# A change to a kernel

A Trainium2 kernel in raw Bass. Each change is traced through the code before it is run; then its result is given, and at the end why.

## The inputs

The reference program's inputs, by name, type and shape:

~~~text
x: float32 [1250, 512]
src: int32 [40000]
dst: int32 [40000]
edge_attr_128: float32 [40000, 128]
edge_weight: float32 [40000]
L0_gnn_wc: float32 [512, 512]
L0_gnn_wn: float32 [512, 512]
L0_gnn_bias: float32 [512]
L1_gnn_Wq: float32 [2, 512, 512]
L1_gnn_bq: float32 [2, 512]
L1_gnn_Wk: float32 [2, 512, 512]
L1_gnn_Wv: float32 [2, 512, 512]
L1_gnn_Wo: float32 [2, 512, 512]
L1_gnn_bo: float32 [2, 512]
L1_gnn_W1: float32 [2, 256, 512]
L1_gnn_b1: float32 [2, 256]
L1_gnn_W2: float32 [2, 512, 256]
L1_gnn_b2: float32 [2, 512]
L1_gnn_g1: float32 [2, 512]
L1_gnn_beta1: float32 [2, 512]
L1_gnn_g2: float32 [2, 512]
L1_gnn_beta2: float32 [2, 512]
L1_gnn_ln_g: float32 [512]
L1_gnn_ln_b: float32 [512]
L2_gnn_W: float32 [512, 512]
L2_gnn_b: float32 [512]
L3_gnn_W_edge: float32 [128, 512]
L3_gnn_b_edge: float32 [512]
L3_gnn_eps: float32 []
L3_gnn_W1: float32 [512, 1024]
L3_gnn_b1: float32 [1024]
L3_gnn_g1: float32 [1024]
L3_gnn_be1: float32 [1024]
L3_gnn_W2: float32 [1024, 512]
L3_gnn_b2: float32 [512]
L3_gnn_g2: float32 [512]
L3_gnn_be2: float32 [512]
L3_gnn_gA: float32 [512]
L3_gnn_bA: float32 [512]
L3_gnn_M1: float32 [512, 1024]
L3_gnn_M2: float32 [1024, 512]
L3_gnn_gB: float32 [512]
L3_gnn_bB: float32 [512]
~~~

## The kernel

This version passes the check below. Parts that the changes do not touch are left out, as marked.

~~~python
import collections
import concourse.bass as bass
from concourse import mybir
F32 = mybir.dt.float32
F32R = mybir.dt.float32r
F16 = mybir.dt.float16
BF16 = mybir.dt.bfloat16
I32 = mybir.dt.int32
U32 = mybir.dt.uint32
U16 = mybir.dt.uint16
ALU = mybir.AluOpType
ACT = mybir.ActivationFunctionType
AX = mybir.AxisListType.X
P = 128
N = 1250
D = 512
E = 40000
NB = -(-N // P)
NP = NB * P
KC = D // P
EC = 320
EP = E // EC
assert EP * EC == E and EP <= P
GT = 4
GE = GT * P
REC = 4
# ... lines 27 to 30 left out
NG = (E + NB * (GE - 1)) // GE
NT = NG * GT
# ... lines 33 to 39 left out
LAYERS = 2
# ... lines 41 to 44 left out
ARENA, ARENA_END = 16512, 229344
NEVER = -2.0 ** 100
BOUND = 2.0 ** 64
class Steps:
    def __init__(self, nc, eng, sem):
        self.sem, self.eng, self.n = nc.alloc_semaphore(sem) if isinstance(sem, str) else sem, eng, 0
    def mark(self, ins):
        ins.then_inc(self.sem, 1)
        self.n += 1
        return self.n
    def then(self, ins):
        self.eng.wait_ge(self.sem, self.mark(ins))
class Region:
    times = collections.Counter()
    def __init__(self, nc, start, end):
        self.nc, self.at, self.end = nc, start, end
    def take(self, name, shape, dt):
        size = {F32: 4, F32R: 4, I32: 4, U32: 4, F16: 2, BF16: 2, U16: 2}[dt]
        for n in shape[1:]:
            size *= n
        Region.times[name] += 1
        again = f"_{Region.times[name]}" if Region.times[name] > 1 else ""
        t = self.nc.alloc_sbuf_tensor_at(name + again, shape, dt, offset=self.at)
        self.at += -(-size // 32) * 32
        assert self.at <= self.end, (name, self.at, self.end)
        return t
class Norm:
# ... lines 72 to 76 left out
    def stats(self, dve, me, b, *rows):
        for j, piece in enumerate(rows):
            me.mark(dve.bn_stats(self.pieces[:, b, j, :], piece))
        dve.wait_ge(me.sem, me.n)
        me.mark(dve.bn_aggr(self.mean_var[:, b, :], self.pieces[:, b, 0:len(rows), :]))
    def variance(self, dve, me, ready, first=0, end=None):
        dve.wait_ge(me.sem, me.n)
        dve.tensor_scalar(self.var[:, first:end], self.mean_var[:, first:end, 1], EPS, None, ALU.add).then_inc(ready, 1)
    def invert(self, dve, me, first=0, end=None):
# ... lines 86 to 91 left out
def gate(eng, sem, value, passed):
    eng.wait_ge(sem, value)
# ... lines 94 to 99 left out
def constants(pool, k, made):
# ... lines 101 to 121 left out
    pool.tensor_scalar(k.pad_rows[:], k.pad_rows[:], float(last_rows(NB - 1)), 1.0, ALU.is_ge, ALU.mult).then_inc(made, 1)
    pool.iota(k.row_of_each[:], pattern=[[1, P], [0, GT]], base=1, channel_multiplier=0,
              allow_small_or_imprecise_dtypes=True).then_inc(made, 1)
MOVED = (0, 1, 3)
PARTS_OF = (lambda k, high, low, c: k.rec[0:EP, c, 0:1], lambda k, high, low, c: k.rec[0:EP, c, 1:2], lambda k, high, low, c: k.rec[0:EP, c, 3:4],
# ... lines 127 to 133 stand in the diff
def updates_to(column):
    return column // UPDATE + 1
DENSE, FIRST_DENSE = 3, 4
def dense_behind(column):
    early, apart = SHOTS - 1, 7
    if column <= early:
        return FIRST_DENSE + column // 3 if column % 3 == 2 else None
    n = FIRST_DENSE + early // 3 + (column - early) // apart
    return n if (column - early) % apart == 0 and n <= 2 * NB else None
def scatter_edges(pool, first, edge_pos, rec, slots_dram, slots, scattered):
    for n, c in enumerate(range(first, EC)):
# ... lines 145 to 150 left out
def sort_edges(nc, k, a):
    S = nc.alloc_semaphore
# ... lines 153 to 163 left out
    r = Region(nc, k.beta_end, k.acc_end)
    prefix_at = r.at
    prefix = r.take("prefix", [P, NK3, EC], F32)
# ... lines 167 to 204 left out
    acc_c, acc_a = (m[:].rearrange("p b n -> p (b n)").rearrange("p (i n) -> p i n", n=512) for m in (k.acc_c, k.acc_a))
# ... lines 206 to 208 left out
    with nc.Block() as block:
        T, THROUGH, AHEAD, M, PAIRS, FROM = range(6)
        @block.sync
        def _(sp):
            sp.wait_ge(cleared, 4)
            sp.dma_start(dst_i[0:EP, :], a.dst.rearrange("(p c) -> p c", c=EC)).then_inc(loaded, 16)
            sp.dma_start(src_i[0:EP, :], a.src.rearrange("(p c) -> p c", c=EC)).then_inc(loaded, 16)
            sp.dma_start(ew_s[0:EP, :], a.edge_weight.rearrange("(p c) -> p c", c=EC)).then_inc(loaded, 16)
# ... lines 217 to 229 left out
            for u in range(2):
                sp.wait_ge(scattered[u], 16 * len([n for n in range(EC - PE_COLS) if n // 8 % 2 == u]))
# ... lines 232 to 236 left out
        def _(pool):
            constants(pool, k, made)
            pool.iota(k.rec[:, :, 3], pattern=[[1, EC]], base=0, channel_multiplier=0,
                      allow_small_or_imprecise_dtypes=True).then_inc(id_made, 1)
            pool.wait_ge(id_made, 1)
            pool.wait_ge(columns_made, 1)
            pool.tensor_scalar(k.rec[:, :, 3], k.rec[:, :, 3], id_col[:, 1:2], None, ALU.add).then_inc(id_made, 1)
            pool.wait_ge(w_high_made, 1)
            pool.tensor_tensor(ew_low[:], ew_s[:], ew_high[:].bitcast(F32), ALU.subtract).then_inc(w_low_made, 1)
            pool.wait_ge(id_made, 2)
            pool.wait_ge(rec_copied, 2)
            pool.wait_ge(pos_ready, 1)
            pool.wait_ge(prefilled, 16)
            scatter_edges(pool, PE_COLS, pos3, k.rec, k.slots3_dram, P * NT, scattered)
            for u in range(2):
                pool.wait_ge(scattered[u], 16 * len([n for n in range(EC - PE_COLS) if n // 8 % 2 == u]))
            pool.wait_ge(placed, 1)
            pool.memset(acc_c[:, CLEARED - BY_DVE_LAST - BY_POOL:CLEARED - BY_DVE_LAST, :], 0.0)
        @block.vector
        def _(dve):
# ... lines 257 to 286 left out
            dve.wait_ge(me.sem, me.n)
# ... lines 288 to 305 left out
            for b in range(NK3):
# ... lines 307 to 309 left out
                if b == 0:
                    dve.wait_ge(me.sem, dloc_made)
# ... lines 312 to 314 left out
                if b >= FIRST_SCANS:
                    for t in range(terms, min(terms + 2, b if b < NK3 - 1 else NK3)):
                        dve.wait_ge(me.sem, scanned[t])
                        dve.scalar_tensor_tensor(prefix[:, t, :], prefix[:, t, :], small[:, M, t:t + 1], is_in[:, t, :], ALU.add, ALU.mult).then_inc(terms_made, 1)
# ... lines 319 to 328 left out
            def column(c):
# ... lines 330 to 337 left out
                dve.tensor_scalar(row_hot[0:EP, u, :], k.node_row[0:EP, 0:NT], slot_tile[0:EP, c:c + 1], None, ALU.is_equal).then_inc(rows_hot, 1)
# ... lines 339 to 381 left out
            def pair_words():
# ... lines 383 to 386 left out
                me.mark(dve.scalar_tensor_tensor(k.words[:, 0:NPAIR // 2, 1], key_row[:], 512.0, turn_of(2, 2), ALU.mult, ALU.add))
                me.mark(dve.tensor_copy(k.words[:, NPAIR // 2, 0:1], ps_rows[:, 3, 0:1]))
# ... lines 389 to 394 left out
            me.mark(dve.memset(k.slot3_src[:, NT:NTX], 0.0))
            me.mark(dve.memset(k.slot3_dst[:, NT:NTX], 0.0))
            me.mark(dve.memset(k.slot_w0[:, NT:NTX], 0.0))
# ... lines 398 to 408 left out
            for q, part in enumerate(MOVED):
                dve.tensor_tensor(slots[:, :, part], ps_p[:, q, :], slots[:, :, part], ALU.add).then_inc(merged, 1)
            me.then(dve.tensor_tensor(pe_w[:], slots[:, :, 2], pe_w[:], ALU.add))
            dve.wait_ge(merged, len(MOVED))
            me.mark(dve.tensor_copy(dst_i3[:, 0, :], slots[:, :, 1]))
            me.then(dve.tensor_copy(k.slot_w0[:, 0:NT], pe_w[:]))
            me.mark(dve.tensor_scalar(dst_i3[:, 1, :], dst_i3[:, 0, :], 255, None, ALU.bitwise_and))
            me.then(dve.tensor_tensor(k.slot_w[:, 1, 0:NT], pe_w[:], k.slot_w0[:, 0:NT], ALU.subtract))
            me.mark(dve.tensor_copy(k.slot3_dst[:, 0:NT], dst_i3[:, 1, :]))
            me.mark(dve.tensor_copy(k.slot3_src[:, 0:NT], slots[:, :, 0]))
            me.then(dve.tensor_copy(slot_wb[:], k.slot_w[:, 1, 0:NT]))
            me.then(dve.tensor_copy(k.slot_w[:, 3, 0:NT], slot_wb[:]))
# ... lines 421 to 427 stand in the diff
                if n == 0:
                    pe.wait_ge(wn_loaded, 16)
                if n == NB:
# ... lines 431 to 483 left out
        def _(act):
# ... lines 485 to 500 left out
            for c in range(PE_COLS):
# ... lines 502 to 505 left out
                for q, part in BY_ACT[c % 2]:
                    last = act.activation(col_part[0:EP, u, q, :], col_hot[0:EP, u, :], ACT.Copy, scale=part(k, ew_high, ew_low, c))
# ... lines 508 to 512 left out
            act.wait_ge(placed, 1)
            act.copy(pe_w[:], ps_p[:, 3, :]).then_inc(high_copied, 1)
            for i in range(CLEARED - BY_DVE_LAST - BY_POOL):
                act.activation(acc_c[:, i, :], k.node_row[:, 0:512], ACT.Copy, scale=0.0)
# ... lines 517 to 522 stand in the diff
    weighted = S("hots_weighted")
    r = Region(nc, k.acc_end, ARENA_END)
    hot_src = r.take("hot_src", [P, 2, GT, C3 + 1], BF16)
    hot_dst, hot_first = r.take("hot_dst", [P, 2, P, GT], BF16), r.take("hot_first", [P, 2, P, GT], BF16)
# ... lines 527 to 533 stand in the diff
            def load(turn):
                dve.reg_load(held, words[0:1, bass.ds(turn, 1)])
            def word_held():
                return dve.snap(held, min_val=0, max_val=2 ** 31 - 1)
            def group_at(word, shift):
                return ((word >> shift) & 127).with_bounds(min_val=0, max_val=NG), ((word >> shift + 7) & 3).with_bounds(min_val=0, max_val=2)
            def build(g, u, group, third):
# ... lines 541 to 544 left out
                for j in range(GT):
                    if j == 2:
                        dve.wait_ge(hots_built, g * 2 + 1)
                        dve.tensor_tensor(hot_first[:, u], hot_dst[:, u], of_tiles(k.slot_w0), ALU.mult)
                    last = dve.tensor_scalar(hot_src[:, u, j, 0:C3], k.node_row[:, bass.ds(col, C3)], k.slot3_src[:, bass.ds(tile0 + j, 1)], None, ALU.is_equal)
                last.then_inc(hots_built, 1)
            def add(g, u, block_of, third, following=None):
                to = dve.snap(block_of * NP + third * C3)
                dve.wait_ge(added, g * 2 + 4)
                for c, acc in enumerate((acc_c, acc_a)):
# ... lines 555 to 557 left out
                    if c == 0 and following is not None:
                        load(following)
            def add_first(g, word):
                add(g, 0, (word >> 27).with_bounds(min_val=0, max_val=NB - 1), ((word >> 25) & 3).with_bounds(min_val=0, max_val=2))
            def add_second(g, word, following=None):
                add(g, 1, ((word >> 9) & 15).with_bounds(min_val=0, max_val=NB - 1), ((word >> 7) & 3).with_bounds(min_val=0, max_val=2), following)
# ... lines 564 to 578 left out
        def _(act):
            with act.Fori(0, NPAIR // 2) as i:
                for u in range(2):
                    g = i * 2 + u
                    act.wait_ge(chunk_done, g * 2 + 2)
                    tile0 = act.value_load(k.tile0[0:1, bass.ds(g, 1)], min_val=0, max_val=NT)
                    act.wait_ge(hots_built, g * 2 + 1)
                    for j in range(GT):
                        for q in range(2):
                            last = act.activation(hot_rest[:, u, j, q, :], hot_dst[:, u, :, j], ACT.Copy, scale=k.slot_w[:, 1 + q, bass.ds(tile0 + j, 1)])
                    last.then_inc(weighted, 1)
        @block.tensor
        def _(pe):
            pe.sem_inc(chunk_done, 4)
            with pe.Fori(0, NPAIR // 2) as i:
                for u in range(2):
                    g = i * 2 + u
                    pe.wait_ge(hots_built, g * 2 + 2)
                    for c in range(2):
                        pe.wait_ge(added, g * 2 + c + 1)
                        for j in range(GT):
                            m = pe.matmul(k.bank[:, 2 * u + c, 0:C3], (hot_dst, hot_first)[c][:, u, :, j], hot_src[:, u, j, 0:C3],
                                          start=(j == 0), stop=(c == 0 and j == GT - 1))
                        if c:
                            pe.wait_ge(weighted, g + 1)
                            for j in range(GT):
                                for q in range(2):
                                    m = pe.matmul(k.bank[:, 2 * u + c, 0:C3], hot_rest[:, u, j, q, :], hot_src[:, u, j, 0:C3],
                                                  start=False, stop=(j == GT - 1 and q == 1))
                        m.then_inc(chunk_done, 1)
class Features:
    def __init__(self, nc, k, a):
        S = nc.alloc_semaphore
# ... lines 612 to 617 left out
    def gather(self, pool, l):
# ... lines 619 to 626 left out
        pool.tensor_copy(ids[:], k.id_idx[:, first * GT:end * GT]).then_inc(self.staged, 1)
# ... lines 628 to 636 left out
            pool.dma_start(k.features_dram[g, :, :], rows[:, g % FRING, :]).then_inc(self.saved[g % FRING], 16)
        for u in range(FRING):
            gate(pool, self.saved[u], 16 * end // FRING, self.passed)
# ... lines 640 to 650 stand in the diff
    GAMMAS, COUNTED = 6, 2
# ... lines 652 to 674 stand in the diff
    y = k.alpha
    def high_of(s):
        return first_high[:] if s == 0 else count_high[:, s % 2]
    with nc.Block() as block:
        @block.gpsimd
        def _(pool):
# ... lines 681 to 689 stand in the diff
            for b in range(NB - len(low_late), NB):
                beta_rest(b)
            for s in range(NB):
                pool.wait_ge(high_made, s + 1)
                if s >= 2:
                    pool.wait_ge(gamma_done, s - 1)
                pool.tensor_tensor(count_low[:, s % 2], k.acc_c[:, :, s * P:(s + 1) * P], high_of(s).bitcast(F32), ALU.subtract).then_inc(low_made, 1)
        @block.tensor
        def _(pe):
# ... lines 699 to 704 left out
            for s in range(NB):
# ... lines 706 to 715 left out
                for b in range(NB):
                    if s == 0:
                        pe.wait_ge(beta_split, b + 1)
                    pe.matmul(to, high_of(s)[:, b, :], beta_low[b][:], start=False, stop=False)
# ... lines 720 to 722 left out
                m.then_inc(gamma_done, 1)
# ... lines 724 to 728 left out
            for b in range(NB):
                pe.wait_ge(x1_ready, b + 1)
                if b >= 4:
                    pe.wait_ge(x1t_copied, b - 3)
                for c in range(KC):
                    t = pe.transpose(k.bank[:, b % 4, c * P:(c + 1) * P], y[:, b, c * P:(c + 1) * P], k.ident[:])
                t.then_inc(x1t_done, 1)
        @block.scalar
        def _(act):
            def high(s):
                act.copy(high_of(s), k.acc_c[:, :, s * P:(s + 1) * P]).then_inc(high_made, 1)
            high(0)
            act.wait_ge(minus_made, 2)
            for s in range(NB):
                act.wait_ge(at_turned, s + 1)
                if s >= ROWS:
                    act.wait_ge(at_stored[s % ROWS], 16 * (s // ROWS))
                act.copy(at_rows[:, s % ROWS, 0:2 * 512].rearrange("p (b n) -> p b n", n=512), k.bank[:, 4 * (s % 2):4 * (s % 2) + 2, :])
                act.copy(at_rows[:, s % ROWS, 2 * 512:NP], k.bank[:, 4 * (s % 2) + 2, 0:NP - 2 * 512]).then_inc(at_copied, 1)
# ... lines 748 to 750 left out
            for s in range(NB):
                if s >= 2:
                    act.wait_ge(logs_masked, s - 1)
                act.activation(above[:, s % 2, :], k.acc_c[:, s, :], ACT.Relu, bias=minus_one[:]).then_inc(counts_above, 1)
                if s == 0:
                    for u in range(ROWS):
                        act.wait_ge(at_stored[u], 16 * len(range(u, NB, ROWS)))
                act.activation(k.log_counts[:, s, :], k.acc_c[:, s, :], ACT.Relu, bias=never[:], scale=NEVER).then_inc(absent, 1)
                act.wait_ge(counts_above, s + 1)
                act.activation(above[:, s % 2, :], above[:, s % 2, :], ACT.Ln, bias=1.0).then_inc(logs_made, 1)
                if s + 3 < NB:
                    act.wait_ge(gamma_done, s + 2)
# ... lines 763 to 765 left out
            act.sqrt(norm.dev[:], norm.var[:]).then_inc(dev_ready, 1)
            for b in range(NB):
                act.wait_ge(x1t_done, b + 1)
                act.copy(k.x1t[:, :, b * P:(b + 1) * P], k.bank[:, b % 4, :].rearrange("p (c n) -> p c n", c=KC)).then_inc(x1t_copied, 1)
        @block.vector
        def _(dve):
# ... lines 772 to 790 stand in the diff
            for b in range(2, NB):
                last = dve.tensor_tensor(of_source[:], of_source[:], k.acc_c[:, b, :], ALU.add)
                if b < NB - 1:
                    me.then(last)
            last.then_inc(sources_summed, 1)
            def log_counts(s):
                dve.wait_ge(logs_made, s + 1)
                dve.wait_ge(absent, s + 1)
                dve.tensor_tensor(k.log_counts[:, s, :], above[:, s % 2, :], k.log_counts[:, s, :], ALU.subtract).then_inc(logs_masked, 1)
            dve.wait_ge(sources_counted, 1)
            me.mark(dve.tensor_copy(inv[:, 0:NB - 1], k.bank[:, 7, 0:NB - 1]))
            me.then(dve.tensor_tensor(inv[:, NB - 1:NB], k.bank[:, 7, NB - 1:NB], k.pad_rows[:], ALU.add))
            me.then(dve.reciprocal(inv[:], inv[:]))
            for s in range(NB):
                log_counts(s)
                dve.wait_ge(gamma_done, s + 1)
                dve.scalar_tensor_tensor(y[:, s, :], k.bank[:, s % GAMMAS, :], inv[:, s:s + 1], y[:, s, :], ALU.mult, ALU.add).then_inc(y_done, 1)
                dve.wait_ge(y_done, s + 1)
                norm.stats(dve, me, s, y[:, s, :])
            norm.variance(dve, me, var_ready)
            dve.wait_ge(dev_ready, 1)
            norm.invert(dve, me)
            for b in range(NB):
                norm.apply(dve, b, y[:, b, :]).then_inc(x1_ready, 1)
            dve.wait_ge(logs_masked, NB)
        @block.sync
        def _(sp):
            for s in range(NB):
# ... lines 819 to 824 stand in the diff
            sp.wait_ge(x1_stored, 16 * NB)
def exact(pe, to, left, right, chunks, arrive=None):
    for n, c in enumerate(chunks):
        if arrive:
# ... lines 829 to 839 left out
def project(nc, k, a, l, at):
    S = at.sem
# ... lines 842 to 848 left out
    r = Region(nc, at.temps, k.tail - 4 * KC * NP)
# ... lines 850 to 853 left out
    rows_a = at.wq_rows
    w_a = Region(nc, at.wq_at + 4 * KC * D, k.tail - 4 * KC * NP).take("wqkv_a", [P, 2, KC, D], F32R)
    r = Region(nc, at.val_start, at.temps)
    rows_b, w_b = r.take("wqkv_rows_b", [P, KC, D], F32), r.take("wqkv_b", [P, 2, KC, D], F32R)
    whole = r.take("qk_whole", [P, 2, NP], F32)
    x = (x_high, x_low)
    rows, w_in = (rows_a, rows_b, rows_a), (w_b, w_a, w_a)
    at.tiles(at.temps, r_rows_a)
# ... lines 862 to 869 stand in the diff
                         (a.L1_gnn_b2, KC), (a.L1_gnn_g2, KC), (a.L1_gnn_beta2, KC)):
                sp.dma_start(at.vec_rows[row:row + n, :], v[bass.ds(l, 1), :].rearrange("l (c p) -> (l c) p", p=P)).then_inc(v_loaded, 16)
                row += n
            sp.wait_ge(w_turned, KC)
            at.load_w(sp, rows_a, 2)
            for n in range(2 * HP):
                sp.wait_ge(split, n + 1)
                sp.dma_start(k.qk_dram[2 * (n // HP), n % HP], high[:, n % 2, :].bitcast(F32)).then_inc(saved, 16)
                sp.dma_start(k.qk_dram[2 * (n // HP) + 1, n % HP], low[:, n % 2, :].bitcast(F32)).then_inc(saved, 16)
                sp.wait_ge(saved, 32 * (n + 1))
            sp.wait_ge(w_turned, 3 * KC)
            at.load_tiles(sp, 0)
# ... lines 882 to 946 left out
        def _(dve):
            me = Steps(nc, dve, at.sem("project_dve"))
# ... lines 949 to 962 left out
            dve.tensor_scalar(at.bq[:], at.vec[:, 0:KC], DH ** -0.5, None, ALU.mult).then_inc(bq_scaled, 1)
# ... lines 964 to 989 left out
def attend(nc, k, a, l, at, features):
    S = at.sem
# ... lines 992 to 1001 left out
    rest = r.take("pv_rest", [P, 2 * P], F32)
    bound = r.take("bound", [P, 4], F32)
    sums, inv = r.take("sums", [P, 2, NB, 2], F32), r.take("inv_s", [P, 2, NB, 2], F32)
# ... lines 1005 to 1022 left out
    with nc.Block() as block:
        @block.gpsimd
        def _(pool):
            features.gather(pool, l)
        @block.sync
        def _(sp):
            for h in range(1, H):
                if h >= 2:
                    sp.wait_ge(scored, place["scores", (h - 1) * NB - 1] + 1)
                at.load_tiles(sp, h)
            sp.wait_ge(half_done, 2 * HALF * (H - 1))
            at.load_wo(sp, 0)
        @block.tensor
        def _(pe):
# ... lines 1037 to 1077 left out
            following = iter(plan)
# ... lines 1079 to 1096 left out
        def _(act):
# ... lines 1098 to 1110 left out
            def copy_rest(m):
# ... lines 1112 to 1115 left out
                act.copy(rest[v0:v0 + DH, :], k.bank[s0:s0 + DH, 3, columns]).then_inc(rest_copied, 1)
# ... lines 1117 to 1128 left out
        def _(dve):
            me = Steps(nc, dve, at.sem("attend_dve"))
            def take(n):
                i = place["scores", n]
                dve.wait_ge(scored, i + 1)
                if n >= AHEAD:
                    dve.wait_ge(turned, 2 * (n - AHEAD) + 2)
                dve.tensor_tensor_reduce(out=thirds(p[:, n % AHEAD, :]), in0=k.bank[:, 0:3, 0:THIRD], in1=thirds(k.log_counts[:, n % NB, :]),
                                         scale=-1.0, scalar=-NEVER / 2, op0=ALU.add, op1=ALU.min, accum_out=bound[:, n % 4:n % 4 + 1]).then_inc(taken, 1)
# ... lines 1138 to 1142 left out
            def add(m):
                dve.wait_ge(rest_copied, m + 1)
                v0, _, rows, columns = batch_rows(m)
                dve.tensor_tensor(rows, k.bank[v0:v0 + DH, 3, columns], rest[v0:v0 + DH, :], ALU.add).then_inc(batch_added, 1)
            def invert(pair):
# ... lines 1148 to 1150 left out
                dve.tensor_copy(spread_inv(pair).rearrange("p b (u d) -> p b u d", u=2), inv[:, pair % 2].unsqueeze(3).to_broadcast([P, NB, 2, DH])).then_inc(inv_ready, 1)
            def divide(pair):
                dve.wait_ge(batch_added, 2 * HALF * (pair + 1))
                i = place["spread", pair]
                dve.wait_ge(scored, i + 1)
                rows = at.agg[:, pair, :]
                dve.tensor_tensor(rows, rows, flat[:, 0:NP], ALU.mult).then_inc(taken, 1)
            dve.memset(p[:, :, SCORES:NP], 0.0).then_inc(pads_zeroed, 1)
            following = iter(plan)
# ... lines 1160 to 1178 left out
def finish_layer(nc, k, a, l, at, following):
    S = at.sem
# ... lines 1181 to 1187 left out
    norm = Norm(nc, r, "bn", KC)
# ... lines 1189 to 1193 left out
    with nc.Block() as block:
        @block.sync
        def _(sp):
            for j in (1, 2):
                at.load_wo(sp, j)
            if following:
                following.load_w(sp, following.wq_rows, 0)
# ... lines 1201 to 1231 left out
        def _(act):
            def copies(first, end):
                for n, (j, c, o, to) in list(enumerate(turns))[first:end]:
                    act.wait_ge(w_turned, n + 1)
                    act.copy(to, k.bank[:, n % 2, 0:o * P]).then_inc(w_copied, 1)
            def root(turn, o):
                act.wait_ge(var_ready, turn * KC + o + 1)
                act.sqrt(norm.dev[:, o:o + 1], norm.var[:, o:o + 1]).then_inc(dev_ready, 1)
            copies(0, KC)
            for o in range(KC):
                root(0, o)
                if o == 0:
                    copies(KC, len(turns))
            for n in range(3 * FP):
                act.wait_ge(h_done, n + 1)
                c = WIDE[n % 3]
                act.activation(hid[:, n // 3, c:c + C3], k.bank[:, 2 + n % 4, 0:C3], ACT.Relu,
                               bias=at.vec[:, at.B1 + n // 3:at.B1 + n // 3 + 1]).then_inc(h_copied, 1)
            for o in range(KC):
                root(1, o)
        @block.vector
        def _(dve):
            me = Steps(nc, dve, at.sem("finish_dve"))
            def add_and_norm(done, added, bias, gain, beta, turn):
                def normalise(o):
# ... lines 1257 to 1261 left out
                    dve.tensor_scalar(k.x1t[:, o, 0:W3], k.x1t[:, o, 0:W3], scale[:, o:o + 1], shift[:, o:o + 1], ALU.mult, ALU.add).then_inc(x_ready, 1)
# ... lines 1263 to 1277 left out
def layer_state(nc, k, a, l):
    at = Names()
    def sem(name):
        return nc.alloc_semaphore(f"{name}_{l}")
    at.sem, at.l = sem, l
    at.BO, at.G1, at.BETA1, at.B1, at.B2, at.G2, at.BETA2, at.NV = 4, 8, 12, 16, 18, 22, 26, 30
    r = Region(nc, k.layers_start, k.tail - 4 * KC * NP)
    at.vec_rows = r.take("vec_rows", [at.NV, P], F32)
    at.vec = r.take("vec", [P, at.NV], F32)
    at.bq = r.take("bq8", [P, KC], F32)
    at.agg = Region(nc, r.at, k.tail).take("agg_t", [P, HP, NP], F32)
    at.agg_end = r.at + 4 * HP * NP
    at.val_start = r.at + 4 * NP
    r = Region(nc, at.val_start, k.tail - 4 * KC * NP)
    at.val = r.take("val", [P, H, NB, P], F32R)
    at.temps = r.at
    by_parity = at.val[:].rearrange("p (h u) b n -> p h u b n", u=2)
    at.val_high = lambda u: by_parity[:, :, u, :, u * DH:(u + 1) * DH]
    at.val_low = lambda u: by_parity[:, :, u, :, (1 - u) * DH:(2 - u) * DH]
    at.loaded = [[sem(f"tile{u}{j}_loaded") for j in range(6)] for u in range(2)]
    def tiles(start, low_start):
        r = Region(nc, start, low_start)
        at.keys, at.queries = r.take("keys", [P, 2, NP], F32R), r.take("queries", [P, 2, NP], F32R)
        at.tiles_end, at.low_tiles_start = r.at, low_start
        r = Region(nc, low_start, k.tail - 4 * KC * NP)
        at.queries_low = r.take("queries_low", [P, 2, NP], F32R)
        at.low_tiles_end = r.at
    def load_tiles(sp, h):
        u, pair = h % 2, h // 2
        rows = slice(DH * u, DH * (u + 1))
        for j, (to, kind) in enumerate(((at.keys[0:DH, u, :], 2), (at.keys[DH:P, u, :], 3),
# ... lines 1309 to 1311 left out
    at.tiles, at.load_tiles = tiles, load_tiles
    at.wo_loaded = [sem(f"wo12_loaded{j}") for j in range(3)]
    def wo_rows(start):
        r = Region(nc, at.agg_end, start)
        small = [r.take(f"wo12_rows{j}", [P, n, m], F32) for j, n, m in ((1, FF // P, D), (2, KC, FF))]
        r = Region(nc, start, k.tail - 4 * KC * NP)
        at.wo_rows = [r.take("wo12_rows0", [P, KC, D], F32)] + small
        at.wo_rows_end = r.at
# ... lines 1320 to 1322 left out
    at.wo_rows_at, at.load_wo = wo_rows, load_wo
    at.wq_at = at.temps + 2 * 4 * 2 * NP + 2 * 4 * KC * NP
    at.wq_rows = Region(nc, at.wq_at, k.tail - 4 * KC * NP).take("wqkv_rows_a", [P, KC, D], F32)
    at.w_loaded = [sem(f"wqkv_loaded{j}") for j in range(3)]
    def load_w(sp, rows, j):
        w = (a.L1_gnn_Wq, a.L1_gnn_Wk, a.L1_gnn_Wv)[j]
# ... lines 1329 to 1336 stand in the diff
        finish_layer(nc, k, a, l, at, states[l + 1] if l + 1 < LAYERS else None)
ERING = 4
def message_weights(nc, k):
    m = Names()
    S = nc.alloc_semaphore
    m.w_loaded, m.eps_loaded, m.got_e = S("we_loaded"), S("eps_loaded"), [S(f"got_e{u}") for u in range(ERING)]
    m.w_split, m.one_set, m.eps_added = S("we_split"), S("one_set"), S("eps_added")
    r = Region(nc, k.tail - 4 * KC * NP, k.tail)
# ... lines 1345 to 1348 left out
    m.one, m.one_eps = r.take("one", [P, 1], F32), r.take("one_eps", [P, 1], F32)
    m.features = k.features_dram.rearrange("g p n -> (g p) n")
    def load(sp, g, r):
        sp.dma_start(m.ea[:, r].rearrange("p j n -> p (j n)"),
                     m.features[bass.ds(g * P, P), :]).then_inc(m.got_e[r], 16)
    m.load = load
    return m
def layer2(nc, k, a, messages):
    S = nc.alloc_semaphore
# ... lines 1358 to 1367 left out
    r = Region(nc, k.x3_end, k.tail - 4 * KC * NP)
# ... lines 1369 to 1372 left out
    part = r.take("l2_part", [P, 2, D], F32)
# ... lines 1374 to 1383 left out
    with nc.Block() as block:
# ... lines 1385 to 1412 left out
        def _(pool):
            pool.wait_ge(rows_loaded[0], 16)
            for b in range(NB):
                for n, (first, _) in enumerate(BATCHES):
                    if b == first:
                        pool.wait_ge(x1_loaded[n], 16)
                pool.tensor_tensor(x[:, b, :], x[:, b, :], shift[:], ALU.add).then_inc(x1b_ready, 1)
            pool.wait_ge(rows_loaded[2], 16)
            for b in range(NB):
                pool.wait_ge(x2_ready, b + 1)
                pool.tensor_tensor(x[:, b, :], z[:, b, :], bias[:], ALU.add).then_inc(x2b_ready, 1)
            pool.wait_ge(rows_loaded[3], 16)
            for b in range(NB):
                pool.wait_ge(x3_ready, b + 1)
                pool.tensor_tensor(z[:, b, :], x[:, b, :], b_edge[:], ALU.add).then_inc(table_ready, 1)
# ... lines 1428 to 1511 left out
        def _(dve):
# ... lines 1513 to 1516 left out
            for n, (first, end) in enumerate(BATCHES):
# ... lines 1518 to 1535 left out
                dve.scalar_tensor_tensor(offset[:, first:end], norms[1].mean_var[:, first:end, 0], -1.0, norms[1].dev[:, first:end],
                                         ALU.mult, ALU.mult).then_inc(offset_ready, 1)
# ... lines 1538 to 1547 left out
            dve.tensor_scalar(messages.minus_r[:], k.ident[:], -1.0, None, ALU.mult).then_inc(messages.w_split, 1)
# ... lines 1549 to 1554 left out
            for n, (first, end) in enumerate(last_batches):
                for b in range(first, end):
# ... lines 1557 to 1560 left out
                    dve.tensor_tensor(part[:, b % 2, :], k.bank[:, 6 + b % 2, :], h[:, b, :], ALU.add).then_inc(y_done, 1)
# ... lines 1562 to 1577 left out
def edge_messages(nc, k, a, messages):
    S = nc.alloc_semaphore
# ... lines 1580 to 1585 left out
    ea, w_high, w_low, minus_r, one = messages.ea, messages.w_high, messages.w_low, messages.minus_r, messages.one
# ... lines 1587 to 1593 left out
    with nc.Block() as block:
        @block.sync
        def _(sp):
            for g in range(ERING, ERING + NG % ERING):
                sp.wait_ge(turned_e, g - ERING + 1)
                messages.load(sp, g, g % ERING)
            with sp.Fori(0, (NG - ERING) // ERING) as i:
                for v in range(ERING):
                    g = NG % ERING + ERING + v
                    sp.wait_ge(turned_e, i * ERING + g - ERING + 1)
                    messages.load(sp, i * ERING + g, g % ERING)
        @block.gpsimd
        def _(pool):
            for g in range(NG):
                for j in range(GT):
                    t = g * GT + j
                    if g >= XRING:
                        pool.wait_ge(added_x, 2 * GT + t - XRING * GT + 1)
                    pool.indirect_dma_start(out=xg[:, g % XRING, j, :], out_offset=None, in_=k.table_dram,
                                            in_offset=bass.IndirectOffsetOnAxis(ap=k.src_idx[:, t:t + 1], axis=0)).then_inc(got_x[g % XRING], 16)
# ... lines 1614 to 1666 left out
        def _(act):
# ... lines 1668 to 1677 left out
            def apart_from(g, u, j):
                act.activation(distance[:, u, j, :], k.row128f[:], ACT.Abs, bias=k.slot_dst[:, bass.ds(g * GT + j, 1)], scale=-1.0).then_inc(apart, 1)
# ... lines 1680 to 1713 left out
        def _(dve):
# ... lines 1715 to 1742 left out
            dve.tensor_scalar(agg, k.x3[:].rearrange("p b f -> p (b f)"), messages.one_eps[:], None, ALU.mult).then_inc(agg_added, 2)
# ... lines 1744 to 1755 left out
def widen(nc, k, a):
    S = nc.alloc_semaphore
# ... lines 1758 to 1768 left out
    norm = Norm(nc, r, "norm31", NB)
# ... lines 1770 to 1773 left out
    for n, (_, end) in enumerate(BATCHES):
# ... lines 1775 to 1778 left out
    with nc.Block() as block:
        @block.sync
        def _(sp):
            for c in range(KC):
                sp.dma_start(raw[:, c, :], a.L3_gnn_W1[c * P:(c + 1) * P, :]).then_inc(w_loaded[c], 16)
            for j, v in enumerate((a.L3_gnn_g1, a.L3_gnn_be1)):
                sp.dma_start(vec_rows[2 * KC * j:2 * KC * (j + 1), :], v.rearrange("(c p) -> c p", p=P)).then_inc(vec_loaded, 16)
            sp.dma_start(bias[:], row_of(a.L3_gnn_b1)).then_inc(bias_loaded, 16)
        @block.gpsimd
        def _(pool):
            for c in (0, 2):
                pool.wait_ge(w_high, c + 1)
                pool.tensor_tensor(w[:, 1, c, :], raw[:, c, :], w[:, 0, c, :].bitcast(F32), ALU.subtract).then_inc(w_low[0], 1)
# ... lines 1792 to 1825 left out
        def _(act):
            for b in range(NB):
                if b >= 2 and b % 2 == 0:
                    c = b // 2 - 1
                    act.wait_ge(w_loaded[c], 16)
                    act.copy(w[:, 0, c, :], raw[:, c, :]).then_inc(w_high, 1)
                act.wait_ge(h_turned, b + 1)
                act.copy(k.wide_t[:, b, 0, 0:KC, :], k.bank[:, b % 4, :].rearrange("p (c n) -> p c n", c=KC)).then_inc(h_high, 1)
            for n, (batch, c) in enumerate(turns):
                first, end = BATCHES[batch]
                if c == 0:
                    act.wait_ge(var_ready, batch + 1)
                    act.sqrt(norm.dev[:, first:end], norm.var[:, first:end]).then_inc(dev_ready, 1)
                act.wait_ge(turned_z, n + 1)
                if n >= 2:
                    act.wait_ge(gelu_low, n - 1)
                wide_of = (end - first) * P
                act.activation(gelu[:, n % 2, 0:wide_of], k.bank[:, n % 4, 0:wide_of], ACT.Gelu, bias=vec[:, 2 * KC + c:2 * KC + c + 1], scale=vec[:, c:c + 1])
                act.activation(k.wide_t[:, first:end, 0, c, :], k.bank[:, n % 4, 0:wide_of].rearrange("p (b n) -> p b n", n=P), ACT.Gelu,
                               bias=vec[:, 2 * KC + c:2 * KC + c + 1], scale=vec[:, c:c + 1]).then_inc(gelu_high, 1)
        @block.vector
        def _(dve):
# ... lines 1848 to 1865 left out
            def normalise(batch):
# ... lines 1867 to 1869 left out
                for j in range(first, end):
                    norm.apply(dve, j, wide[:, j, :]).then_inc(scaled, 1)
# ... lines 1872 to 1891 left out
def finish_model(nc, k, a, out):
    S = nc.alloc_semaphore
# ... lines 1894 to 1913 left out
    r.at = rows_at + 4 * (NB - 8) * 2 * KC * P
# ... lines 1915 to 1951 left out
    with nc.Block() as block:
        @block.sync
        def _(sp):
            def load(to, matrix, j, sem):
                sp.dma_start(to[:, 2 * j:2 * j + 2, :], matrix[2 * j * P:2 * (j + 1) * P, :].rearrange("(c p) n -> p c n", p=P)).then_inc(sem, 16)
# ... lines 1957 to 1980 left out
        def _(pool):
            for b in range(NB):
                if b == 4:
                    for c in range(KC):
                        pool.wait_ge(m1_high, c + 1)
                        pool.tensor_tensor(m1[:, 1, c, :], m1_raw[:, c, :], m1[:, 0, c, :].bitcast(F32), ALU.subtract).then_inc(m1_low, 1)
                pool.wait_ge(gelu_done[0], b + 1)
                pool.tensor_tensor(y[:, b, :], y[:, b, :], k.x3[:, b, :], ALU.add).then_inc(x3_added[0], 1)
            for j in range(KC):
                pool.wait_ge(m2_high, j + 1)
                pool.tensor_tensor(w[:, 1, 2 * j:2 * j + 2, :], m2_raw[:, 2 * j:2 * j + 2, :], w[:, 0, 2 * j:2 * j + 2, :].bitcast(F32), ALU.subtract).then_inc(m2_low, 1)
            pool.wait_ge(last_rows_loaded, 32)
            for b in range(NB):
                pool.wait_ge(x3_added[0], b + 1)
                pool.tensor_tensor(k.x3[:, b, :], k.x3[:, b, :], shift_b[:], ALU.add).then_inc(x3_added[1], 1)
# ... lines 1996 to 2097 left out
        def _(dve):
            me = Steps(nc, dve, "finish_model_dve")
            def first_norm(which, span, step):
                first, end = span
                norm, banks = norms[which][0], (tuple(range(8)), last_banks)[which]
# ... lines 2103 to 2110 left out
                for b in range(first, end):
# ... lines 2112 to 2114 left out
                    norm.affine(dve, me, b, y[:, b, :], gain, shift).then_inc(scaled[which], 1)
            def second_norm(which, span, step):
                first, end = span
                norm = norms[which][1]
# ... lines 2119 to 2124 left out
                if not which:
                    dve.scalar_tensor_tensor(offset[:, first:end], norm.mean_var[:, first:end, 0], -1.0, norm.dev[:, first:end],
                                             ALU.mult, ALU.mult).then_inc(offset_ready, 1)
                    return
                for b in range(first, end):
                    norm.apply(dve, b, y[:, b, :]).then_inc(result[1], 1)
# ... lines 2131 to 2158 left out
def program(nc, a, out):
# ... lines 2160 to 2173 left out
    k.slot_dst = r.take("slot_dst", [P, NT], F32)
    k.src_idx = r.take("src_idx", [P, NT], U32)
    k.deg = r.take("deg", [P, NB], F32)
    k.deg_end = k.late_start = r.at
    k.id_idx = r.take("id_idx", [P, NT], U32)
    k.layers_start = r.at
    k.before = r.take("before", [P, P], F32)
    k.ones = r.take("ones", [P, P], F32)
    k.node_row_at = r.at
# ... lines 2183 to 2185 left out
    k.row_of_each_end = r.at
# ... lines 2187 to 2192 left out
    k.rec_at = r.at
    k.rec = r.take("rec", [P, EC, REC], F32)
    k.slot3_src, k.slot3_dst, k.slot_w0 = r.take("slot3_src", [P, NTX], F32), r.take("slot3_dst", [P, NTX], F16), r.take("slot_w0", [P, NTX], BF16)
    k.slot_w_at = r.at
    k.slot_w = Region(nc, r.at, k.slot_w_at + 5 * 4 * EC).take("slot_w", [P, 4, NTX], F32)
    k.slot_w_end = r.at = k.slot_w_at + 5 * 4 * EC
    k.tile0, k.words, k.blk_f = r.take("tile0", [1, NPAIR], I32), r.take("words", [1, NPAIR // 2 + 1, 2], U16), r.take("blk_f", [1, NG], F32)
    k.beta_end = r.at
    k.acc_c = r.take("acc_c", [P, NB, NP], F32)
    k.acc_a = r.take("acc_a", [P, NB, NP], F32)
    k.acc_end = r.at
    k.tail = ARENA_END - 2 * 2 * NB * NP
    r = Region(nc, k.tail, ARENA_END)
    k.log_counts = r.take("log_counts", [P, NB, NP], F32)
    k.beta_whole = nc.alloc_sbuf_tensor_at("beta_whole", [P, NB, D], F32, offset=ARENA_END - 4 * NB * D)
# ... lines 2208 to 2220 stand in the diff
    k.x3 = r.take("x3", [P, NB, D], F32)
    k.x3_end = r.at
    messages = message_weights(nc, k)
    layer2(nc, k, a, messages)
# ... lines 2225 to 2232 left out
_INS = ["x", "src", "dst", "edge_attr_128", "edge_weight", "L0_gnn_wc", "L0_gnn_wn", "L0_gnn_bias",
# ... lines 2234 to 2252 left out
~~~

## The check

Each version is built for the chip and then run in the instruction-level simulator with its race detector on. The run must end, and the outputs must be finite and agree with the reference within bounds. A version can fail by a data race, a semaphore race, a deadlock, NaN or inf, wrong values, a read of memory that it has not written, or a refusal by the build. The simulator fills memory that was never written with NaN and refuses most reads of bytes that still belong to an earlier tile. The race detector takes semaphore waits and drains, with what follows from them, as order. Queue order serves between TensorE's matmuls and transposes, except in the row-tile case below; on another engine it does not order a compute instruction's write after an earlier compute instruction's read, whatever the distance. It also counts as data races, when nothing orders them, two engines on one PSUM bank and 32-partition quadrant, reads included; two matmuls from different row tiles of one tiling mode into one bank and quadrant; and two Pool instructions in which different Q7 cores both read or both write the same 16 partitions, the cores being counted from each operand's start partition. A wait on an engine's compute instruction covers its earlier compute instructions. Most reads of SBUF or PSUM bytes last written under another tensor's name are refused, padding included.

## Change 1, to the kernel above

~~~diff
--- before.py
+++ after.py
@@ -127,7 +127,7 @@
             lambda k, high, low, c: high[0:EP, c:c + 1].bitcast(F32), lambda k, high, low, c: low[0:EP, c:c + 1].bitcast(F32))
 BY_DVE = ((list(enumerate(PARTS_OF))[0:1]), (list(enumerate(PARTS_OF))[0:2]))
 BY_ACT = ((list(enumerate(PARTS_OF))[1:]), (list(enumerate(PARTS_OF))[2:]))
-CLEARED, BY_POOL, BY_DVE_LAST = 19, 6, 4
+CLEARED, BY_POOL, BY_DVE_LAST = 19, 10, 0
 PE_COLS = 168
 PARTS = 5
 SHOTS, UPDATE = 9, 4
@@ -421,7 +421,6 @@
             me.then(dve.tensor_tensor(k.slot_w[:, 2, 0:NT], k.slot_w[:, 1, 0:NT], k.slot_w[:, 3, 0:NT], ALU.subtract))
             me.mark(dve.tensor_copy(k.slot_w[:, 1, 0:NT], k.slot_w[:, 3, 0:NT]))
             dve.memset(k.slot_w[:, :, NT:NTX], 0.0)
-            dve.memset(acc_c[:, CLEARED - BY_DVE_LAST:CLEARED, :], 0.0)
         @block.tensor
         def _(pe):
             def dense(n):
@@ -517,6 +516,22 @@
             for q, (part, to) in enumerate(zip(MOVED, (k.src_idx, k.slot_dst, k.id_idx))):
                 act.wait_ge(merged, q + 1)
                 act.copy(to[:], slots[:, :, part])
+def take_ids_apart(nc, k, pool, numbers):
+    me = Steps(nc, pool, "numbers_pool")
+    dst_part, bits, number = numbers
+    id_part = k.id_idx[:].bitcast(I32)
+    me.then(pool.tensor_copy(dst_part[:], k.slot_dst[:]))
+    for q, (part, op, n) in enumerate(((dst_part, ALU.bitwise_and, 255), (dst_part, ALU.arith_shift_right, 8),
+                                       (id_part, ALU.arith_shift_right, 9), (id_part, ALU.bitwise_and, 511))):
+        me.mark(pool.tensor_scalar(bits[:, q, :], part[:], n, None, op))
+    pool.wait_ge(me.sem, me.n)
+    me.mark(pool.tensor_copy(k.slot_dst[:], bits[:, 0, :]))
+    me.then(pool.tensor_copy(number[:], bits[:, 1:4, :]))
+    me.then(pool.tensor_scalar(number[:, 0, :], number[:, 0, :], 8.0, None, ALU.mult))
+    me.then(pool.tensor_tensor(number[:, 1, :], number[:, 0, :], number[:, 1, :], ALU.add))
+    me.then(pool.tensor_scalar(number[:, 1, :], number[:, 1, :], float(EC), None, ALU.mult))
+    me.then(pool.tensor_tensor(number[:, 2, :], number[:, 1, :], number[:, 2, :], ALU.add))
+    me.then(pool.tensor_copy(k.id_idx[:], number[:, 2, :]))
 def edge_matrices(nc, k):
     S = nc.alloc_semaphore
     hots_built, chunk_done, added = S("hots_built"), S("chunk_done"), S("chunk_added")
@@ -527,7 +542,12 @@
     hot_rest = r.take("hot_rest", [P, 2, GT, 2, P], BF16)
     acc_c, acc_a = (m[:].rearrange("p b n -> p (b n)") for m in (k.acc_c, k.acc_a))
     words = k.words[:].rearrange("p i h -> p (i h)").bitcast(I32)
+    numbers = (r.take("dst_part", [P, NT], I32), r.take("part_bits", [P, 4, NT], I32),
+               Region(nc, k.rec_at, k.rec_at + 4 * EC * REC).take("part_numbers", [P, 3, NT], F32))
     with nc.Block() as block:
+        @block.gpsimd
+        def _(pool):
+            take_ids_apart(nc, k, pool, numbers)
         @block.vector
         def _(dve):
             held = dve.alloc_register("pair_word")
@@ -640,11 +660,11 @@
 LAYER_GROUPS = NG // LAYERS
 FRING = 4
 assert LAYERS * LAYER_GROUPS == NG and LAYER_GROUPS % FRING == 0
-def layer0(nc, k):
+def layer0(nc, k, following):
     S = nc.alloc_semaphore
     gamma_done, y_done, sources_summed, sources_counted = S("gamma_done"), S("y0_done"), S("sources_summed"), S("sources_counted")
     var_ready, dev_ready, x1_ready, x1_stored = S("var0_ready"), S("dev0_ready"), S("x1_ready"), S("x1_stored")
-    x1t_done, x1t_copied, ids_made = S("x1t_transposed"), S("x1t_copied"), S("ids_made")
+    x1t_done, x1t_copied = S("x1t_transposed"), S("x1t_copied")
     minus_made, absent = S("minus_one_made"), S("absent_masked")
     beta_split, high_made, low_made = S("beta_split"), S("count_high_made"), S("count_low_made")
     counts_above, logs_made, logs_masked = S("counts_above"), S("logs_made"), S("logs_masked")
@@ -652,23 +672,19 @@
     ROWS = 3
     at_turned, at_copied, at_stored, deg_summed = S("at_turned"), S("at_copied"), [S(f"at_stored{u}") for u in range(ROWS)], S("deg_summed")
     at_rows = Region(nc, k.acc_end, ARENA_END).take("at_rows", [P, ROWS, NP], F32)
-    r = Region(nc, k.acc_end - 4 * NB * NP, k.tail - 4 * KC * NP)
+    r = Region(nc, k.acc_end + 4 * ROWS * NP + 4 * NB * P, ARENA_END - 4 * NB * D)
     inv = r.take("inv0", [P, NB], F32)
     norm = Norm(nc, r, "norm0", NB)
+    r = Region(nc, k.acc_end - 4 * NB * NP, k.tail - 4 * KC * NP)
     of_source, above = r.take("of_source", [P, NP], F32), r.take("counts_above", [P, 2, NP], F32)
     over_turned = r
-    r = Region(nc, k.rec_at, k.beta_end)
-    dst_part, bits, number = r.take("dst_part", [P, NT], I32), r.take("part_bits", [P, 4, NT], I32), r.take("part_numbers", [P, 3, NT], F32)
-    early = Region(nc, r.at, k.beta_end)
-    low_early = [early.take("beta_low0", [P, D], F32R), early.take("beta_low1", [P, D], F32R),
-                 Region(nc, k.node_row_at, k.row_of_each_end - 64).take("beta_low2", [P, D], F32R)]
     biases = Region(nc, k.row_of_each_end - 64, k.row_of_each_end)
     minus_one, never = biases.take("minus_one", [P, 1], F32), biases.take("never", [P, 1], F32)
-    over_numbers = Region(nc, k.rec_at, r.at)
-    low_mid = [over_numbers.take(f"beta_low{3 + i}", [P, D], F32R) for i in range(5)]
+    over_rows, over_slots = Region(nc, k.node_row_at, k.row_of_each_end - 64), Region(nc, k.rec_at, k.beta_end)
+    low_early = [over_rows.take("beta_low0", [P, D], F32R)] + [over_slots.take(f"beta_low{1 + i}", [P, D], F32R) for i in range(7)]
     over_matrix = Region(nc, over_turned.at, k.tail - 4 * KC * NP)
     low_late = [over_matrix.take(f"beta_low{8 + i}", [P, D], F32R) for i in range(2)]
-    beta_low = low_early + low_mid + low_late
+    beta_low = low_early + low_late
     over_x1t = Region(nc, k.tail - 4 * KC * NP, k.tail)
     count_high, count_low = over_x1t.take("count_high", [P, 2, NB, P], F32R), over_x1t.take("count_low", [P, 2, NB, P], F32R)
     first_high = Region(nc, k.acc_end + 4 * ROWS * NP, ARENA_END - 4 * NB * D).take("first_count_high", [P, NB, P], F32R)
@@ -681,9 +697,6 @@
             def beta_rest(b):
                 pool.tensor_tensor(beta_low[b][:], k.beta_whole[:, b, :], k.beta[:, b, :].bitcast(F32), ALU.subtract).then_inc(beta_split, 1)
             for b in range(len(low_early)):
-                beta_rest(b)
-            pool.wait_ge(ids_made, 1)
-            for b in range(len(low_early), NB - len(low_late)):
                 beta_rest(b)
             pool.wait_ge(at_turned, NB)
             pool.wait_ge(deg_summed, 1)
@@ -772,19 +785,7 @@
             me = Steps(nc, dve, "layer0_dve")
             dve.memset(minus_one[:], -1.0).then_inc(minus_made, 1)
             dve.memset(never[:], -NEVER).then_inc(minus_made, 1)
-            id_part = k.id_idx[:].bitcast(I32)
-            me.then(dve.tensor_copy(dst_part[:], k.slot_dst[:]))
-            for q, (part, op, n) in enumerate(((dst_part, ALU.bitwise_and, 255), (dst_part, ALU.arith_shift_right, 8),
-                                               (id_part, ALU.arith_shift_right, 9), (id_part, ALU.bitwise_and, 511))):
-                me.mark(dve.tensor_scalar(bits[:, q, :], part[:], n, None, op))
-            dve.wait_ge(me.sem, me.n)
-            me.mark(dve.tensor_copy(k.slot_dst[:], bits[:, 0, :]))
-            me.then(dve.tensor_copy(number[:], bits[:, 1:4, :]))
-            me.then(dve.scalar_tensor_tensor(number[:, 1, :], number[:, 0, :], 8.0, number[:, 1, :], ALU.mult, ALU.add))
-            me.then(dve.scalar_tensor_tensor(number[:, 2, :], number[:, 1, :], float(EC), number[:, 2, :], ALU.mult, ALU.add))
-            dve.tensor_copy(k.id_idx[:], number[:, 2, :]).then_inc(ids_made, 1)
             dve.tensor_reduce(k.deg[:], k.acc_a[:], axis=AX, op=ALU.add).then_inc(deg_summed, 1)
-            dve.wait_ge(ids_made, 1)
             dve.wait_ge(at_turned, NB)
             dve.wait_ge(deg_summed, 1)
             me.then(dve.tensor_tensor(of_source[:], k.acc_c[:, 0, :], k.acc_c[:, 1, :], ALU.add))
@@ -819,6 +820,9 @@
                 sp.wait_ge(at_copied, s + 1)
                 sp.dma_start(k.at_dram[:, :, s, :].rearrange("b p n -> p b n"),
                              at_rows[:, s % ROWS, :].rearrange("p (b n) -> p b n", n=P)).then_inc(at_stored[s % ROWS], 16)
+            sp.wait_ge(gamma_done, NB)
+            sp.wait_ge(absent, NB)
+            following.load_w(sp, following.wq_rows, 0)
             for b in range(NB):
                 sp.wait_ge(x1_ready, b + 1)
                 sp.dma_start(k.x1_dram[b * P:(b + 1) * P, :], y[:, b, :]).then_inc(x1_stored, 16)
@@ -862,8 +866,6 @@
     with nc.Block() as block:
         @block.sync
         def _(sp):
-            if l == 0:
-                at.load_w(sp, rows_a, 0)
             at.load_w(sp, rows_b, 1)
             row = 0
             for v, n in ((a.L1_gnn_bq, KC), (a.L1_gnn_bo, KC), (a.L1_gnn_g1, KC), (a.L1_gnn_beta1, KC), (a.L1_gnn_b1, FF // P),
@@ -1329,8 +1331,7 @@
         sp.dma_start(rows[:], w[bass.ds(l, 1), :, :].rearrange("l (o p) i -> p (l o) i", p=P)).then_inc(at.w_loaded[j], 16)
     at.load_w = load_w
     return at
-def layer1(nc, k, a, features):
-    states = [layer_state(nc, k, a, l) for l in range(LAYERS)]
+def layer1(nc, k, a, features, states):
     for l, at in enumerate(states):
         project(nc, k, a, l, at)
         attend(nc, k, a, l, at, features)
@@ -2208,13 +2209,14 @@
     k.x1t = nc.alloc_sbuf_tensor_at("x1t", [P, KC, NP], F32, offset=k.tail - 4 * KC * NP)
     used = nc.snapshot_sems()
     features = Features(nc, k, a)
+    states = [layer_state(nc, k, a, l) for l in range(LAYERS)]
     used_by_edges = nc.snapshot_sems()
     sort_edges(nc, k, a)
     edge_matrices(nc, k)
-    layer0(nc, k)
+    layer0(nc, k, states[0])
     nc.clear_and_free_semaphores(nc.allocated_since(used_by_edges))
     nc.all_engine_barrier()
-    layer1(nc, k, a, features)
+    layer1(nc, k, a, features, states)
     nc.clear_and_free_semaphores(nc.allocated_since(used))
     nc.all_engine_barrier()
     r = Region(nc, k.late_start, ARENA_END)
~~~

### Trace

1. The diff, hunk by hunk.
 - BY_POOL goes 6 to 10, BY_DVE_LAST 4 to 0, and the last DVE memset of acc_c is dropped.
 - take_ids_apart is new, on Pool, in the edge_matrices block. It touches slot_dst, id_idx, dst_part, part_bits and part_numbers.
 - The same work and ids_made leave layer0's DVE and Pool streams.
 - inv0 and norm0 move from the start of acc_a to acc_end + 4*ROWS*NP + 4*NB*P, and of_source and above now start acc_a.
 - The beta_low tiles are placed anew.
 - The load of wq_rows moves from project to layer0's sync stream, behind gamma_done and absent.
 - The layer states are made earlier.

2. Clearing. ACT clears range(19-0-10), blocks 0..8. Pool clears 9:19, which is the old 9:15 plus the old DVE 15:19, so coverage is the same. Pool waits `placed` only, while the old DVE memset stood after all DVE work. Do late DVE operands sit in blocks 15..18, bytes 30720..38911 from beta_end? The places of pe_w, dst_i3 and slot_wb are in lines left out, so this stays undecided.

3. Pool chain. Three `then` calls (dst_part; the pair of copies; the product by 8) and the ones after them put a wait between each write and its reader. The four bit operations share one wait before bits is read. slot_dst is overwritten after dst_part was waited for, and id_idx is overwritten last. All are SBUF operands on 128 partitions. Numbers: 8*q + r, then times 320, then plus the low part, as before, and below 2^24. Is a 32-bit bitwise_and or shift legal on Pool? The Trainium skill does not say, so no finding rests on it.

4. Space for the Pool temporaries. NG = (40000+5110)//512 = 88 and NT = 352. dst_part takes 1408 bytes and part_bits 5632. part_numbers takes 4224 inside rec's 5120, and rec is dead after sort_edges. Whether dst_part and part_bits stay below beta_whole, at 229344-20480 = 208864, depends on acc_end, whose full sum is in lines left out.

5. beta_low. One tile of 2048 goes over node_row and seven (14336) from rec_at. The old layout took 11264+4096 = 15360 from the same start under the same limit, so the new one fits. With the number tiles gone from layer0, no wait on ids_made is needed for these writes. Indices run 0..7 early and 8..9 late, so NB - len(low_late) = 8 still meets them, and beta_split still reaches 10.

6. The early weight load. Semaphores of `states` are allocated before the `used_by_edges` snapshot, so the clear after layer0 spares w_loaded[0], and the later clear from `used` takes it. The handle is states[0].wq_rows, which project also reads as at.wq_rows. The load waits gamma_done 10, which needs low_made 10 and high_made 10, and absent 10, which follows ACT's last read of acc_c. gamma_done 10 also implies y_done progress where a bank comes round, and y waits sources_counted, so of_source's readers are behind it. Does the load reach `above`, still read by DVE under logs_masked? wq_rows ends 116384 bytes after layers_start, but the place of above relative to that includes lines left out. The wait introduces no cycle, since nothing that it waits for depends on the load or the x1 stores.

7. The new place of inv and norm0. They start at acc_end + 15360 + 5120 and must end by ARENA_END - 20480 = 208864. What else owns those bytes in layer0? `k.tail = ARENA_END - 2 * 2 * NB * NP` = 229344 - 51200 = 178144. log_counts is [P, 10, 1280] F32, 51200 bytes, covering 178144..229343. Is acc_end + 20480 above 178144? That needs acc_end > 157664. The Region for of_source, above and low_late runs from acc_end - 51200, and count_high occupies 157664..178143. at_rows starts at acc_end and is live beside count_high. If acc_end were below 157664, the first three-row ring of 15360 bytes would either meet count_high or end below 157664. For the latter, acc_end would have to be at most 142304. Yet the listed takes alone give 16512 + 4288 + 1024 + at least 15360 + 102400 = 139584, before node_row and the left-out takes, and k.alpha and k.beta are 20480 each. ACT's wait on every at_stored before log_counts[0] also shows that at_rows shares log_counts' bytes. So inv and norm0 lie inside log_counts.

8. Which slice? With acc_end near 186000, inv is near 206480, and (206480-178144)/5120 = 5.5, so slice 5; a few thousand bytes lower gives slice 4. Before the change these tiles lay at acc_end - 51200, below 178144, clear of log_counts.

9. Run it for slice 5. ACT writes `k.log_counts[:, s, :]` at s=5 after `act.wait_ge(logs_masked, s - 1)`, value 4, which DVE gives in log_counts(3). At the end of ACT's trip s=4 it waits gamma_done 6, and PE's gammas 0..5 use banks 0..5. DVE reads inv in `scalar_tensor_tensor(y[:, s, :], ..., inv[:, s:s + 1], ...)` for s=3 after log_counts(3), and again at s=4. norm.stats also writes pieces and mean_var there. Nothing printed makes ACT's write at s=5 wait on y_done 4 or 5. The read and the write are unordered: a data race.

10. A further consequence. At s=5 DVE waits absent 6, subtracts in place over log_counts[5], and then reads inv[:, 5:6] from bytes last written under log_counts. That is a read of foreign bytes on every schedule. It is met after the unordered pair of step 9, since ACT's write at s=5 stands before it.

11. First trips. For s=0..3 ACT writes 178144..198623, below inv, so the fault begins only near s=4 or 5. The last trips, s=6..9, write above norm0, but variance and invert would still use damaged statistics.

12. Weighing. The main finding is inv and norm0 inside log_counts, with ACT's write unordered against DVE's reads and statistics writes. The foreign read follows it, and wrong values would follow that. The Pool bit operations remain an undecided build question, and the wider Pool memset an undecided overlap. The forecast is a data race in layer0.

Verdict before the run: it fails with a data race (chance of passing: 8 in 100).

### Result

The version was refused by the build.

~~~text
AssertionError: tensor_scalar on nc.gpsimd: op0=bitwise_and and op1=bypass must each be one of bypass, add, subtract, mult, max, min, is_equal, is_gt, is_ge, is_le, is_lt, the Pool engine's TENSOR_SCALAR op set (neuron-cc: NCC_IXCG966 "Instruction engine check failed (Pool)"; a bit-vector op pair is a Vector-engine-only form there, NCC_IBIR766). not_equal and the bit-vector ops run on nc.vector.tensor_scalar; divide, pow, mod and abs_max on neither engine's tensor_scalar
  line 2215, in program: edge_matrices(nc, k)
  line 548, in edge_matrices: @block.gpsimd
  line 550, in _: take_ids_apart(nc, k, pool, numbers)
  line 526, in take_ids_apart: me.mark(pool.tensor_scalar(bits[:, q, :], part[:], n, None, op))
~~~

## Trying a fix

The build refuses `op0=bitwise_and` in Pool's `tensor_scalar`. Change 1 moved the four bit operations from layer0's DVE stream into `take_ids_apart`; the loop's first is `ALU.bitwise_and` with 255, and both `arith_shift_right` entries and the mask 511 are absent from the listed Pool set too. A repair can let DVE make `bits` inside edge_matrices and Pool wait for five increments: one copy and four bit operations. Pool's copies, products and sums can stay. Steps 7 to 10 also find `inv0` and `norm0` inside `log_counts`. They must avoid the early weight load as well, so they go behind `low_late`: of_source, above, two beta_low tiles, inv0 and norm0 need the same total from `k.acc_end - 4 * NB * NP` as before the change.

~~~diff
--- before.py
+++ after.py
@@ -517,13 +517,16 @@
                 act.wait_ge(merged, q + 1)
                 act.copy(to[:], slots[:, :, part])
-def take_ids_apart(nc, k, pool, numbers):
-    me = Steps(nc, pool, "numbers_pool")
-    dst_part, bits, number = numbers
+def take_bits(dve, k, bits_made, numbers):
+    dst_part, bits, _ = numbers
     id_part = k.id_idx[:].bitcast(I32)
-    me.then(pool.tensor_copy(dst_part[:], k.slot_dst[:]))
+    dve.tensor_copy(dst_part[:], k.slot_dst[:]).then_inc(bits_made, 1)
+    dve.wait_ge(bits_made, 1)
     for q, (part, op, n) in enumerate(((dst_part, ALU.bitwise_and, 255), (dst_part, ALU.arith_shift_right, 8),
                                        (id_part, ALU.arith_shift_right, 9), (id_part, ALU.bitwise_and, 511))):
-        me.mark(pool.tensor_scalar(bits[:, q, :], part[:], n, None, op))
-    pool.wait_ge(me.sem, me.n)
+        dve.tensor_scalar(bits[:, q, :], part[:], n, None, op).then_inc(bits_made, 1)
+def take_ids_apart(nc, k, pool, bits_made, numbers):
+    me = Steps(nc, pool, "numbers_pool")
+    _, bits, number = numbers
+    pool.wait_ge(bits_made, 5)
     me.mark(pool.tensor_copy(k.slot_dst[:], bits[:, 0, :]))
     me.then(pool.tensor_copy(number[:], bits[:, 1:4, :]))
@@ -545,10 +548,12 @@
     numbers = (r.take("dst_part", [P, NT], I32), r.take("part_bits", [P, 4, NT], I32),
                Region(nc, k.rec_at, k.rec_at + 4 * EC * REC).take("part_numbers", [P, 3, NT], F32))
+    bits_made = S("id_bits_made")
     with nc.Block() as block:
         @block.gpsimd
         def _(pool):
-            take_ids_apart(nc, k, pool, numbers)
+            take_ids_apart(nc, k, pool, bits_made, numbers)
         @block.vector
         def _(dve):
+            take_bits(dve, k, bits_made, numbers)
             held = dve.alloc_register("pair_word")
             def load(turn):
@@ -673,7 +678,4 @@
     at_turned, at_copied, at_stored, deg_summed = S("at_turned"), S("at_copied"), [S(f"at_stored{u}") for u in range(ROWS)], S("deg_summed")
     at_rows = Region(nc, k.acc_end, ARENA_END).take("at_rows", [P, ROWS, NP], F32)
-    r = Region(nc, k.acc_end + 4 * ROWS * NP + 4 * NB * P, ARENA_END - 4 * NB * D)
-    inv = r.take("inv0", [P, NB], F32)
-    norm = Norm(nc, r, "norm0", NB)
     r = Region(nc, k.acc_end - 4 * NB * NP, k.tail - 4 * KC * NP)
     of_source, above = r.take("of_source", [P, NP], F32), r.take("counts_above", [P, 2, NP], F32)
@@ -685,4 +687,6 @@
     over_matrix = Region(nc, over_turned.at, k.tail - 4 * KC * NP)
     low_late = [over_matrix.take(f"beta_low{8 + i}", [P, D], F32R) for i in range(2)]
+    inv = over_matrix.take("inv0", [P, NB], F32)
+    norm = Norm(nc, over_matrix, "norm0", NB)
     beta_low = low_early + low_late
     over_x1t = Region(nc, k.tail - 4 * KC * NP, k.tail)
~~~

Only DVE now runs bit operations, and Pool's first access follows all five DVE increments, so its overwrite of `slot_dst` and its reads of `bits` are ordered. The statistics sit clear of `log_counts`, and DVE first writes them after `at_turned` and `deg_summed`. One semaphore is added. What remains is the wider Pool memset of `acc_c`, which may meet late DVE operands placed in left-out lines, and the early weight load against `above`. Both may hide a race. Chance of passing: 66 in 100.

The patched version passed the check.

The run confirms that with bit operations on DVE, and `inv0` and `norm0` behind `low_late`, the version passes; it was not run on a chip. The patch cures the refusal for the check. It gives up part of the move to Pool: one copy and four operations. The statistics' new place was not tested alone, so its need is not proven. That they "must avoid the early weight load" rests on `acc_end`, set in left-out lines: a guess. The wider memset passed.

## Why change 1 failed

The rule that decides the case comes from the message: an ALU op that Vector's `tensor_scalar` takes may lie outside Pool's set, and the build checks this as each instruction is traced. The second op, which the call leaves out, becomes bypass, which is in the set, so op0 alone is at fault. Before the change the same four operations stood in layer0 as `dve.tensor_scalar(bits[:, q, :], part[:], n, None, op)`. The engine protected them there.

On a chip. The build refuses this version, so no program exists and nothing reaches a chip.

The trace in hindsight. Step 3 went wrong. It asked "Is a 32-bit bitwise_and or shift legal on Pool?" and let no finding rest on it. The printed code showed a pattern: every other Pool `tensor_scalar` printed uses add, mult or a comparison, while the one tensor bit operation printed outside the change is on `dve`: `dve.tensor_scalar(dst_i3[:, 1, :], dst_i3[:, 0, :], 255, None, ALU.bitwise_and)`. The engine move was the one new thing about these operations, so it deserved to weigh heavily. A build refusal also comes before any race, which the forecast in step 12 did not weigh. Two slips decide nothing: step 2 says that Pool waits `placed` only, but Pool's waits on `scattered` stand before that one, and the bytes that step 7 gives to `count_high` are those of `count_high` and `count_low` together.

Steps 7 to 11 name a second fault: `inv0` and `norm0` inside `log_counts`. No run tested it alone, so the race is not shown. Step 8's "acc_end near 186000" rests on left-out lines, so the slice number is not established. The patched version does not have this placement: it takes both from `over_matrix`, behind `low_late`, under the limit `k.tail - 4 * KC * NP`, below `log_counts`.

To carry over. When a change moves `tensor_scalar` work from Vector to Pool, check each ALU op against Pool's own set before tracing races; `bitwise_and` in Pool's `tensor_scalar` is refused while the program is being built.
